# A change to a kernel

A Trainium2 kernel in raw Bass. Each change is traced through the code before it is run; then its result is given, and at the end why.

## The inputs

From the reference program:

~~~python
kernel_name = 'mk_gnn_resnorm_d2_gnn_r16_2f83c0'
~~~

The reference program's inputs, by name, type and shape:

~~~text
x: float32 [2500, 128]
src: int32 [82500]
dst: int32 [82500]
edge_attr_100: float32 [82500, 100]
edge_weight: float32 [82500]
L0_gnn_mlp_w1: float32 [6, 100, 128]
L0_gnn_mlp_b1: float32 [6, 128]
L0_gnn_mlp_w2: float32 [6, 128, 128]
L0_gnn_mlp_b2: float32 [6, 128]
L0_gnn_conv_w1: float32 [6, 128, 128]
L0_gnn_conv_w2: float32 [6, 128, 128]
L0_gnn_conv_b2: float32 [6, 128]
L0_gnn_lin_w: float32 [6, 128, 128]
L0_gnn_lin_b: float32 [6, 128]
L1_gnn_W1: float32 [3, 128, 128]
L1_gnn_b1: float32 [3, 128]
L1_gnn_W2: float32 [3, 128, 128]
L1_gnn_b2: float32 [3, 128]
L1_gnn_eps: float32 [3]
~~~

## The kernel

This version passes the check below. Parts that the changes do not touch are left out, as marked.

~~~python
import concourse.bass as bass
from concourse import mybir
from contextlib import ExitStack
import math
P = 128
N = 2500
E = 82500
F = 128
G = 100
L0 = 6
L1 = 3
TPG = 4
GE = TPG * P
M = 4
U = 24
J = U // M
NIT = 7
BLK = 125
BLOCKS = -(-N // BLK)
# ... lines 20 to 31 stand in the diff
BT = BG * TPG
NG = BG * L0 * NIT
EP = NG * GE
FAR = 4096
REC = 104
# ... lines 37 to 39 left out
COL_LOCAL, COL_DST, COL_CUT = 101, 102, 103
WIN, PWIN = 32, 128
KMAX = N // WIN + 1
CH = 512
NCH = -(-N // CH)
NP = NCH * CH
START_MAX = N
NCOL = N + WIN
# ... lines 48 to 59 stand in the diff
RANK_CHUNKS = [(b, min(b + RANK_BLOCKS, BLOCKS)) for b in range(0, BLOCKS, RANK_BLOCKS)]
# ... lines 61 to 64 left out
LN_EPS = 1e-5
EW_W1, EW_W2, EW_N = 0, F, 2 * F
ONES_ROW = 96
G1 = 112
NW_CW2, NW_LIN, NW_NEXT, NW_CB2, NW_LB, NW_N = 0, F, 2 * F, 3 * F, 3 * F + 1, 3 * F + 2
# ... lines 70 to 72 left out
def use_of(u):
    return u // M * (M - 1) + u % M - 1
def permuted(u):
    return u % M == 0
def gnn_program(nc, xT_d, srcc_d, dst_d, plan_d, ew_d, attr_d, rec_d, edge_w_d, b2_d, first_w_d, node_w_d, gin_w_d,
                ident_d, iota_d, out_d):
    f32, i32, bf16, i16 = mybir.dt.float32, mybir.dt.int32, mybir.dt.bfloat16, mybir.dt.int16
    ACT, ALU, AX = mybir.ActivationFunctionType, mybir.AluOpType, mybir.AxisListType
# ... lines 81 to 85 left out
    with ExitStack() as ctx:
        def sb(name, shape, dt=f32):
            return ctx.enter_context(nc.sbuf_tensor(name, shape, dt))
        def psum(name, n):
            return [ctx.enter_context(nc.psum_tensor(f"{name}{i}", [P, 512], f32)) for i in range(n)]
        def sem(name):
            return ctx.enter_context(nc.semaphore(name))
        def slot_sems(name, n=M):
            return [sem(f"{name}{i}") for i in range(n)]
        hT = sb("hT", [P, NP])
        aggT = sb("aggT", [P, AGG])
        ident_lane = sb("ident_lane", [P, P + 1])
        ident, lane = ident_lane[:, 0:P], ident_lane[:, P:P + 1]
        mean_mat = sb("mean_mat", [P, P])
# ... lines 100 to 104 left out
        early_now = sb("early_now", [P, NIT], i32)
        slack = sb("slack", [P, 1])
        sorted_dst = sb("sorted_dst", [P, 1])
# ... lines 108 to 113 stand in the diff
        eps1 = sb("eps1", [P, 1])
# ... lines 115 to 121 stand in the diff
        prel = sb("prel", [P, PT])
        pcut = sb("pcut", [P, PT])
# ... lines 124 to 130 stand in the diff
        span_i = sb("span_i", [P, 1], i32)
        span_s = sb("span_s", [P, 1], i32)
        passes = sb("passes", [P, 1], i32)
        counts = sb("counts", [P, NB + 1, NCOL], bf16)
        src_all = sb("src_all", [P, NG * TPG], i32)
# ... lines 136 to 139 left out
        TABLES, ALL = (4 * TPG + 5) * NG, (NB + 1) * NCOL // 2
# ... lines 141 to 143 left out
        rec, at = after(TABLES, RT * REC)
# ... lines 145 to 158 left out
        rec = rec.rearrange("p (t r) -> p t r", r=REC)
# ... lines 160 to 169 left out
        ones_mat = sb("ones_mat", [P, P], bf16)
# ... lines 171 to 176 left out
        most_edges = sb("most_edges", [P, NCH + 1])
        most_edges_i = sb("most_edges_i", [P, 1], i32)
        buffers = sb("buffers", [P, AS + 2, GE])
        attr = buffers[0:G1, 0:AS]
        select = buffers[:, AS:AS + 2]
        xT = buffers[:, 0:NCH, :].rearrange("p c n -> p (c n)")
# ... lines 183 to 185 left out
        src_f, block_f, limits = (spare[:, spare_at + i * RT:spare_at + i * RT + n] for i, n in
                                  enumerate((RT, RT, BLOCKS + 1)))
        tile_block = spare[:, 3 * GE + 64:3 * GE + 64 + PT]
        pends_all = spare[:, 5 * GE:5 * GE + 2 * PT]
        rows = sb("rows", [P, RS, GE])
        stage = rows[:, 0:NCH, :]
        plan = rows[:, NCH, 0:NG + NIT]
# ... lines 193 to 200 left out
        xc = sb("xc", [P, 2, GE])
        first_w = xc[:, 1, 0:F]
        ex_msg = sb("ex_msg", [P, 4, GE])
        ex, msg = ex_msg[:, 0:2, :], ex_msg[:, 2:4, :]
        stage_one, step_one = ex[:, 0, :], ex[:, 1, :]
        hid = sb("hid", [P, 3, GE])
        lg = msg
# ... lines 208 to 213 left out
        ps_h, ps_w, (ps_a, ps_g) = (psum(name, 2) for name in ("ps_h", "ps_w", "ps_a"))
        ps_turn = [ps_a, ps_g]
        ps_rank = ps_h + ps_w + ps_turn
# ... lines 217 to 222 stand in the diff
        ends_reduced, cosine_done, ready = sem("ends_reduced"), sem("cosine_done"), sem("ready")
        length_set, rec_in, perm_clear = sem("length_set"), sem("rec_in"), sem("perm_clear")
        buckets_set, rank_sum, rank_used = sem("buckets_set"), sem("rank_sum"), sem("rank_used")
        rec_set, scattered, pends_set, pends_reduced = (sem(s) for s in
# ... lines 227 to 236 left out
        attr_in, rows_in = slot_sems("attr_in", AS), slot_sems("rows_in", RS)
# ... lines 238 to 253 left out
        proj_done, proj_copied = sem("proj_done"), sem("proj_copied")
        n_prod1, n_clamp, n_exp, n_act, n_ssp, n_prod2 = (sem(s) for s in
            ("n_prod1", "n_clamp", "n_exp", "n_act", "n_ssp", "n_prod2"))
        turned, staged, rest_done = sem("turned"), sem("staged"), sem("rest_done")
# ... lines 258 to 265 stand in the diff
            ("each_idx", "each_rows", "each_hot", "each_agg", "each_add", "each_slice"))
        table_blocks = [bass.AP(tensor=t.tensor, offset=0, ap=[[F, P], [BLK * F, BLOCKS], [1, F]]) for t in table_d]
        table_rows = [t.rearrange("(c j p) f -> c p j f", j=CH // P, p=P) for t in table_d]
        def load_starts(engine, starts, first, most):
            return nc.values_load_multi_w_load_instructions(starts[0:1, bass.ds(first, TPG)], engines=(engine,),
                                                            min_val=0, max_val=most,
                                                            skip_runtime_bounds_check_because="clamped where written")[1]
        def load_start(engine, starts, at, most):
            return nc.values_load_multi_w_load_instructions(starts[0:1, bass.ds(at, 1)], engines=(engine,),
                                                            min_val=0, max_val=most,
                                                            skip_runtime_bounds_check_because="clamped where written")[1][0]
# ... lines 277 to 282 left out
            def did(self, op):
                op.then_inc(self.sem, 1)
                self.n += 1
            def sync(self):
                self.eng.wait_ge(self.sem, self.n)
        class Uses:
# ... lines 289 to 299 left out
            def value(self, u):
# ... lines 301 to 305 left out
            def wait_step(self, sem, u):
                self.eng.wait_ge(sem, self.reg(U, u + 1))
            def wait_permuted(self, sem, u):
                self.eng.wait_ge(sem, self.value(u))
            def wait_count(self, sem, j):
                self.eng.wait_ge(sem, self.reg(BG, j + 2))
            def wait_attr(self, u):
                self.eng.wait_ge(attr_in[u % AS], self.reg(J, u // M + 1, 16))
            def wait_select(self, u):
# ... lines 315 to 327 stand in the diff
            return min(CH, N - c * CH)
        def col(t, c):
            return t[:, c * CH:(c + 1) * CH]
        def load_early(eng, it, least=0):
            return eng.value_load(early_now[0:1, bass.ds(it, 1)], min_val=least, max_val=EARLY)
        def load_most_edges(eng):
            eng.wait_ge(counts_ready, 1)
# ... lines 335 to 421 left out
        def _(pool):
# ... lines 423 to 444 left out
            pool.partition_all_reduce(pends_all, pends, P, RMAX).then_inc(pends_reduced, 1)
            K = load_passes(pool)
            def gather(layer, half):
                pool.wait_ge(table_in, layer * (16 * NCH) + 16 * NCH)
                pool.sem_inc(gate, 1)
                with pool.Fori(0, K) as k:
                    for it in range(NIT):
                        uses = Uses(pool, layer * (K * NIT) + k * NIT + it)
                        for u in range(U):
# ... lines 454 to 463 stand in the diff
                                ).then_inc(rows_in[use % RS], 16)
            with pool.Fori(0, L0 // 2) as pair:
# ... lines 466 to 468 left out
            with pool.If(most > COUNT_MAX):
                with pool.Fori(0, L1) as g:
                    pool.wait_ge(table_in, g * (16 * NCH) + (L0 + 2) * (16 * NCH))
# ... lines 472 to 483 left out
        def _(pe):
# ... lines 485 to 488 left out
            def project(d, c, m, copied):
                pe.wait_ge(proj_copied, copied)
                for j in range(CH // P):
                    mm = pe.matmul(ps_t[d % 2][:, j * P:(j + 1) * P], hT[:, c * CH + j * P:c * CH + (j + 1) * P],
                                   m, start=True, stop=True)
                mm.then_inc(proj_done, 1)
# ... lines 495 to 565 left out
            def chunk_prod1(start, done):
                pe.wait_ge(proj_copied, done + (NCH + 1))
                pe.matmul(ps_t[0], node_w[:, NW_CW2:NW_CW2 + F], aggT[:, bass.ds(start, CH)],
                          start=True, stop=True).then_inc(n_prod1, 1)
# ... lines 570 to 579 left out
            def prime(layer):
# ... lines 581 to 583 left out
                for j in range(2):
                    for t in range(TPG):
                        mm = pe.matmul(ps_w[j][:, t * F:(t + 1) * F], ones_row[:, :], b2_row[:, :], start=(t == 0),
                                       stop=(t == TPG - 1), skip_group_check=True)
                mm.then_inc(primed, 1)
            def late_chunks(layer, first):
                pe.wait_ge(node_w_in, layer * 16 + 16)
                pe.wait_ge(add_done[(U - 1) % M], (layer + 1) * (K * (NIT * J)) + PRIME)
                for c in range(first, NCH + 2):
# ... lines 593 to 599 stand in the diff
                        pe.wait_ge(n_ssp, layer * NCH + d + 1)
                        if d >= first + 2:
                            pe.wait_ge(h_done, layer * NCH + d - 1)
                        pe.matmul(ps_w[d % 2][:, :], node_w[:, NW_LIN:NW_LIN + F], hid[:, d % 2, :],
                                  start=True, stop=True).then_inc(n_prod2, 1)
# ... lines 605 to 611 stand in the diff
                with pe.Fori(0, K) as k:
                    with pe.Fori(0, NIT) as it:
                        uses = Uses(pe, layer * (K * NIT) + k * NIT + it).ready(-1, -5)
                        early_step = load_early(pe, it)
                        for i in range(U):
# ... lines 617 to 635 left out
                            if i == 0:
                                with pe.If(early_step > 0):
                                    early = load_early(pe, it, 1)
# ... lines 639 to 645 stand in the diff
                    uses = Uses(pe, layer * (K * NIT) + k * NIT + (NIT - 1))
                    for i in range(U, U + 4):
                        if i - 2 < U:
                            second_product(uses, NIT - 1, i - 2, layer)
                        aggregate(uses, i - 4)
                with pe.If(load_early(pe, NIT - 1) > 0):
# ... lines 652 to 678 stand in the diff
                if c >= 2:
                    pe.wait_ge(n_act, (g + L0) * NCH + c - 1)
                pe.matmul(ps_h[c % 2][:, :], gin_w[:, GW_W1:GW_W1 + F], xc[:, c % 2, :],
                          start=True, stop=True).then_inc(n_prod1, 1)
            def gin_prod2(g, c):
                pe.wait_ge(n_act, (g + L0) * NCH + c + 1)
                if c >= 2:
                    pe.wait_ge(h_done, (g + L0) * NCH + c - 1)
                pe.matmul(ps_w[c % 2][:, :], gin_w[:, GW_W2:GW_W2 + F], hid[:, c % 2, :],
                          start=True, stop=True).then_inc(n_prod2, 1)
            def turn(g, c):
                if c >= 2 or not isinstance(g, int):
                    pe.wait_ge(staged, g * NCH + c - 1)
                for j in range(CH // P):
                    mm = pe.matmul(ps_turn[c % 2][:, j * P:(j + 1) * P], hT[:, c * CH + j * P:c * CH + (j + 1) * P],
# ... lines 694 to 726 left out
            with pe.Else():
# ... lines 728 to 731 left out
                with pe.Fori(0, L1) as g:
# ... lines 733 to 740 left out
                    for c in range(1, NCH + 1):
# ... lines 742 to 749 left out
                        if c < NCH:
                            sums(g, c, 2, range(NB // 2))
# ... lines 752 to 764 stand in the diff
        def _(act):
            act.preload_act_table_set("natural_log_exp_and_others")
            act.sem_inc(proj_copied, 2)
            for s in log_done + seeded + [picked_done]:
                act.sem_inc(s, PRIME)
            def store(rows_of_chunk, c, copies, half):
                def to(table):
                    act.wait_ge(proj_copied, copies + 2)
# ... lines 773 to 781 left out
            def project(table, d, c, half):
                act.wait_ge(proj_done, table * NCH + d + 1)
                act.copy(stage[:, c, :], ps_t[d % 2]).then_inc(proj_copied, 1)
                store(stage[:, c, :], c, table * NCH + d + 1, half)
# ... lines 786 to 804 left out
            def chunk_store(c, done, half):
                act.wait_ge(proj_done, done + NCH)
                act.wait_ge(table_in, (done + (NCH - 1)) * 16)
                act.copy(stage_one, ps_t[0]).then_inc(proj_copied, 1)
                store(stage_one, c, done + NCH, half)
# ... lines 810 to 817 left out
            def late_chunks(layer, first, next_half):
                for c in range(first, NCH + 2):
                    if c < NCH:
                        act.wait_ge(n_clamp, layer * NCH + c + 1)
                        act.activation(xc[:, c % 2, :], xc[:, c % 2, :], ACT.Exp).then_inc(n_exp, 1)
                        act.wait_ge(n_exp, layer * NCH + c + 1)
# ... lines 824 to 830 stand in the diff
                act.wait_ge(primed, layer + 1)
                act.copy(seed_rows[:, :], ps_w[0][:, 0:F]).then_inc(seed_kept, 1)
                act.wait_ge(seed_kept, layer + 1)
                with act.Fori(0, K) as k:
                    with act.Fori(0, NIT) as it:
# ... lines 836 to 838 left out
                        for u in range(U):
# ... lines 840 to 842 left out
# ... lines 843 to 849 stand in the diff
                            act.activation(xc[:, u % 2, :], xc[:, u % 2, :], ACT.Ln, bias=half_col[:, :]
# ... lines 851 to 864 left out
                act.wait_ge(proj_done, layer * NCH + 2 * NCH)
                act.wait_ge(h_kept, layer * NCH + NCH + 1)
                act.dma_start(node_w[:, :], node_w_d[bass.ds(layer + 1, 1)].rearrange("a p t -> (a p) t")
                              ).then_inc(node_w_in, 16)
            act.wait_ge(table_in, (L0 + 1) * NCH * 16)
            def layer_norm(r):
                for c in range(NCH + 3):
                    if c < NCH:
# ... lines 873 to 879 stand in the diff
                        if d >= 2:
                            act.wait_ge(ln_done, r * NCH + d - 1)
                        act.activation(ex[:, d % 2, :], ps_w[d % 2][:, :], ACT.Ln, bias=eps_col[:, :]
                                       ).then_inc(ln_log, 1)
                        act.wait_ge(ln_log, r * NCH + d + 1)
                        act.activation(ex[:, d % 2, :], ex[:, d % 2, :], ACT.Exp, scale=-0.5).then_inc(ln_inv, 1)
                    if c >= 3 and r == 0:
                        act.wait_ge(ln_done, c - 2)
                        act.copy(col(xT, c - 3), col(hT, c - 3)).then_inc(ln_keep, 1)
# ... lines 889 to 911 left out
            with act.Else():
                for c in range(NCH - 1):
                    keep_turned(0, c)
                with act.Fori(0, L1) as g:
# ... lines 916 to 926 left out
                    for c in range(NCH + 1):
# ... lines 928 to 931 left out
                        if c < NCH:
# ... lines 933 to 935 left out
                            act.copy(aggT[:, c * CH:c * CH + nodes_in(c)], ps_t[c % 2][:, 0:nodes_in(c)]
                                     ).then_inc(agg_in, 1)
                    keep_turned(g + 1, NCH - 2)
# ... lines 939 to 945 stand in the diff
                              stage[:, c, 0:full * F].rearrange("p (j f) -> p j f", f=F)).then_inc(out_done, 16)
                rest = min(N - c * CH, CH) - full * P
# ... lines 948 to 952 left out
        def _(dve):
# ... lines 954 to 979 left out
            bucket3 = bucket.rearrange("p (b t) -> p b t", t=RT)
            total3 = total.rearrange("p (b t) -> p b t", t=RT)
# ... lines 982 to 988 stand in the diff
            steps.sync()
            dve.tensor_tensor(bucket3, above3[:, 0:BLOCKS, :], above3[:, 1:BLOCKS + 1, :], ALU.subtract
                              ).then_inc(buckets_set, 1)
            steps.did(dve.tensor_reduce(block_f, above3[:, 1:BLOCKS, :].rearrange("p b t -> p t b"), AX.X, ALU.add))
            dve.tensor_scalar(cut[:, :], len_raw, 0.0, CUTOFF, ALU.max, ALU.min).then_inc(length_set, 1)
# ... lines 994 to 1034 left out
            dve.tensor_copy(pos_i, pos_f).then_inc(rec_set, 1)
# ... lines 1036 to 1038 left out
            steps.did(dve.tensor_tensor(cut[:, :], cut[:, :], len_raw, ALU.mult))
# ... lines 1040 to 1048 stand in the diff
                                        tile_start[:, 1:BLOCKS].unsqueeze(1).broadcast_to(after_start), ALU.is_ge))
# ... lines 1050 to 1055 stand in the diff
            steps.did(dve.tensor_scalar(src_part, src_all[:, :], LOW - 1, None, ALU.bitwise_and))
# ... lines 1057 to 1094 left out
            dve.wait_ge(select_set, NP_GROUPS)
            steps.did(dve.tensor_scalar(pbase_f[:, :], dst_read, -1.0, float(FAR), ALU.mult, ALU.add))
            steps.sync()
            dve.scalar_tensor_tensor(out=pends[:, PT:2 * PT], in0=dst_read, scalar=0.0, in1=pbase_f[:, :],
# ... lines 1099 to 1112 stand in the diff
                                               in1=sorted_dst[:, :], op0=ALU.is_lt, op1=ALU.mult))
# ... lines 1114 to 1142 left out
            def add_window(uses, u, it):
                if permuted(u):
# ... lines 1145 to 1147 left out
                    for t in range(TPG):
                        window = aggT[:, bass.ds(starts[t], PWIN)]
                        if t:
                            uses.wait_part(t - 1, u)
# ... lines 1152 to 1158 stand in the diff
                    dve.tensor_tensor(window, window, ps_a[:, 0:WIN], ALU.add).then_inc(add_done[u % M], 1)
            def message(uses, turn, it, u):
# ... lines 1161 to 1168 left out
                dve.tensor_tensor(msg[:, u % 2, :], ps_w[u % 2][:, :], gathered, ALU.mult).then_inc(msg_done[u % M], 1)
                if u % M == 1:
                    weigh(uses, u)
            def clear_shift(layer):
                dve.memset(shift[:, :], 0.0).then_inc(shift_set, 1)
# ... lines 1174 to 1180 stand in the diff
                dve.tensor_scalar(pbase_i[:, PAD:PAD + PT], pbase_f[:, :], pshift[:, :], float(START_MAX), ALU.add,
                                  ALU.min).then_inc(win_set, 1)
                dve.tensor_scalar(shift[:, :], shift[:, :], float(WIN), None, ALU.add).then_inc(win_set, 1)
            def window_ready(turn):
                dve.wait_ge(win_set, turn * 6 + 6)
            def count_slices_now(b, n):
                rel_in, below, inside = (in_window[:, j, :] for j in range(3))
                dve.tensor_copy(rel_count[:, :], rel[:, bass.ds(b * BT, BT)]).then_inc(count_slices, 1)
# ... lines 1189 to 1200 left out
            def count_hot(uses, q, n):
# ... lines 1202 to 1208 left out
                dve.tensor_scalar(low_hot[:, q % 2, :], iota[:, 0:LOW], low_count[:, q:q + 1], None, ALU.is_equal)
# ... lines 1210 to 1223 stand in the diff
                dve.tensor_copy(pcut_now[:, :], pcut[:, bass.ds(pfirst, J * TPG)]).then_inc(slices_set, 1)
                dve.wait_ge(slices_set, n * 4 + 4)
            def chunk_clamp(done):
                dve.wait_ge(n_prod1, done)
                dve.tensor_scalar(step_one, ps_t[0], node_w[:, NW_CB2:NW_CB2 + 1], XCLAMP, ALU.add, ALU.min
                                  ).then_inc(n_clamp, 1)
            def chunk_ssp(done):
                dve.wait_ge(n_act, done)
                dve.scalar_tensor_tensor(out=step_one, in0=ps_t[0], scalar=cb2_ln2[:, :],
                                         in1=step_one, op0=ALU.add, op1=ALU.max).then_inc(n_ssp, 1)
            def chunk_h(start, done):
                dve.wait_ge(n_prod2, done)
                dve.wait_ge(h_kept, done)
                for out, signal in ((step_one, h_done), (hT[:, bass.ds(start, CH)], h_kept)):
                    dve.scalar_tensor_tensor(out=out, in0=ps_t[1], scalar=node_w[:, NW_LB:NW_LB + 1],
                                             in1=hT[:, bass.ds(start, CH)], op0=ALU.add, op1=ALU.add
                                             ).then_inc(signal, 1)
# ... lines 1241 to 1243 left out
            def late_chunks(layer, first):
                for c in range(first, NCH + 2):
# ... lines 1246 to 1249 left out
                    if first + 1 <= c <= NCH:
                        d = c - 1
                        dve.wait_ge(n_act, layer * NCH + d + 1)
                        dve.scalar_tensor_tensor(out=hid[:, d % 2, :], in0=ps_h[d % 2][:, :], scalar=cb2_ln2[:, :],
# ... lines 1254 to 1260 stand in the diff
                dve.sem_inc(h_kept, NCH - first)
            with dve.Fori(0, L0) as layer:
# ... lines 1263 to 1266 left out
                with dve.Fori(0, K) as k:
# ... lines 1268 to 1271 left out
                    with dve.Fori(0, NIT) as it:
# ... lines 1273 to 1278 left out
                        for i in range(U):
# ... lines 1280 to 1298 left out
                                    chunk_ssp(layer * NCH + load_early(dve, it, 1))
# ... lines 1300 to 1306 stand in the diff
                                count_slices_now(counted, n)
# ... lines 1308 to 1321 left out
                after_edges(layer)
# ... lines 1323 to 1363 stand in the diff
                dve.tensor_scalar(eps1[:, :], gin_w[:, GW_EPS:GW_EPS + 1], 1.0, None, ALU.add).then_inc(eps1_set, 1)
            def gin_z(g, c):
                dve.wait_ge(eps1_set, g + 1)
                dve.wait_ge(agg_in, g * NCH + c + 3)
                if c >= 2:
                    dve.wait_ge(n_prod1, (g + L0) * NCH + c - 1)
                dve.scalar_tensor_tensor(out=xc[:, c % 2, :], in0=col(hT, c), scalar=eps1[:, :],
                                         in1=col(aggT, c), op0=ALU.mult, op1=ALU.add).then_inc(z_done, 1)
# ... lines 1372 to 1376 left out
            with dve.If(most > COUNT_MAX):
                with dve.Fori(0, L1) as g:
                    set_eps1(g)
                    dve.memset(aggT[:, :], 0.0).then_inc(agg_clear, 1)
                    clear_shift(g + L0)
                    with dve.Fori(0, K) as k:
                        dve.wait_ge(eps1_set, g + 1)
                        dve.wait_ge(agg_clear, g + (L0 + 1))
                        dve.wait_ge(shift_set, g + (L0 + 1))
# ... lines 1386 to 1392 stand in the diff
                            dve.wait_ge(each_slice, n + 1)
# ... lines 1394 to 1405 left out
            with dve.Else():
                with dve.Fori(0, L1) as g:
                    for c in range(NCH + 1):
# ... lines 1409 to 1412 left out
                        if c >= 1:
                            dve.wait_ge(mid_done, g * NCH + c)
                            dve.tensor_tensor(col(lo, c - 1), stage[:, c - 1, :],
                                              col(mid, c - 1), ALU.subtract).then_inc(lo_done, 1)
                    set_eps1(g)
                    for c in range(NCH):
                        gin_z(g, c)
# ... lines 1420 to 1426 stand in the diff
           L1_gnn_W1, L1_gnn_b1, L1_gnn_W2, L1_gnn_b2, L1_gnn_eps):
    import numpy as np
# ... lines 1429 to 1432 left out
    def padded(a, n, value=0):
# ... lines 1434 to 1436 left out
    xT = np.ascontiguousarray(padded(arr(x), NP).T)
    src_c = by_column(padded(arr(src), EP))
    dst_c = by_column(padded(arr(dst), EP, N))
    ew_c = by_column(padded(arr(edge_weight), EP))
# ... lines 1441 to 1451 stand in the diff
    w1[:, ONES_ROW] = arr(L0_gnn_mlp_b1)
    w1[:, ONES_ROW + 1:G + 1] = arr(L0_gnn_mlp_w1)[:, ONES_ROW:]
    edge_w = np.concatenate([w1, arr(L0_gnn_mlp_w2)], axis=2)
    first_w = np.ascontiguousarray(arr(L0_gnn_conv_w1)[0])
    next_w = np.roll(arr(L0_gnn_conv_w1), -1, axis=0)
    edge_w = np.concatenate([edge_w, edge_w[:1]])
    b2_row = np.ascontiguousarray(arr(L0_gnn_mlp_b2)[:, None, :])
    b2_row = np.concatenate([b2_row, b2_row[:1]])
    node_w = np.concatenate([arr(L0_gnn_conv_w2), arr(L0_gnn_lin_w), next_w, arr(L0_gnn_conv_b2)[:, :, None],
                             arr(L0_gnn_lin_b)[:, :, None]], axis=2)
    node_w = np.concatenate([node_w, node_w[:1]])
# ... lines 1463 to 1465 left out
    ident = np.concatenate([np.eye(P, dtype=np.float32), np.arange(P, dtype=np.float32)[:, None]], axis=1)
# ... lines 1467 to 1477 left out
~~~

## The check

Each version is built for the chip and then run in the instruction-level simulator with its race detector on. The run must end, and the outputs must be finite and agree with the reference within bounds. A version can fail by a data race, a semaphore race, a deadlock, NaN or inf, wrong values, a read of memory that it has not written, or a refusal by the build. The simulator fills memory that was never written with NaN and refuses most reads of bytes that still belong to an earlier tile. The race detector takes semaphore waits and drains, with what follows from them, as order. Queue order serves between TensorE's matmuls and transposes, except in the row-tile case below; on another engine it does not order a compute instruction's write after an earlier compute instruction's read, whatever the distance. It also counts as data races, when nothing orders them, two engines on one PSUM bank and 32-partition quadrant, reads included; two matmuls from different row tiles of one tiling mode into one bank and quadrant; and two Pool instructions in which different Q7 cores both read or both write the same 16 partitions, the cores being counted from each operand's start partition. A wait on an engine's compute instruction covers its earlier compute instructions. Most reads of SBUF or PSUM bytes last written under another tensor's name are refused, padding included.

## Change 1, to the kernel above

~~~diff
--- before.py
+++ after.py
@@ -20,12 +20,9 @@
 NP_GROUPS = NIT * J
 NQ_GROUPS = NIT * J * (M - 1)
 REAL = -(-E // GE)
-FIRST = REAL - NQ_GROUPS
-RT, PT = FIRST * TPG, NP_GROUPS * TPG
+QT, PT = NQ_GROUPS * TPG, NP_GROUPS * TPG
+RT = -(-(E - QT * P) // (2 * P)) * 2
 assert RT + BLOCKS <= PT
-LAST_TILES = -(-(E - (REAL - 1) * GE) // P)
-LAST_USE = (REAL - FIRST - 1) - (NIT - 1) * J * (M - 1)
-assert LAST_USE == J * (M - 1) - 1
 AS, RS = M, 6
 assert J * (M - 1) % RS == 0
 BG = -(-REAL // (L0 * NIT))
@@ -48,12 +45,11 @@
 AGG = N + PWIN
 NB = NP // P
 PAD = 2 * TPG
+LEAD = M
 PRIME = 2
-ORDER = [2, 3, 0, 1, 4]
-EARLY_AT = [4, 6]
+EARLY_AT = [3, 5, 6]
 EARLY = len(EARLY_AT)
 ADD_LAG = 6
-EARLY_FROM = 2 * CH
 COUNT_MAX = 255
 LOW = P
 RANK_BLOCKS = 3
@@ -108,6 +104,7 @@
         edge_w = sb("edge_w", [P, EW_N])
         b2_row = sb("b2_row", [1, F])
         seed_rows = sb("seed_rows", [P, F])
+        centring = edge_w[:, 0:P]
         node_w = sb("node_w", [P, NW_N])
         cb2_ln2 = sb("cb2_ln2", [P, 1])
         gin_w = node_w[:, 0:GW_N]
@@ -115,7 +112,7 @@
         rel = sb("rel", [P, NG * TPG])
         cut = sb("cut", [P, NG * TPG])
         base_f = sb("base_f", [P, NG])
-        base_i = sb("base_i", [P, NG], i32)
+        base_i = sb("base_i", [P, LEAD + NG], i32)
         pbase_f = sb("pbase_f", [P, PT])
         pbase_i = sb("pbase_i", [P, PAD + PT], i32)
         block_i = sb("block_i", [P, PAD + PT], i32)
@@ -124,7 +121,6 @@
         shift = sb("shift", [P, 1])
         pshift = sb("pshift", [P, 1])
         pspan_max = sb("pspan_max", [P, 1])
-        pdst_max = sb("pdst_max", [P, 1])
         pspan_i = sb("pspan_i", [P, 1], i32)
         pspan_s = sb("pspan_s", [P, 1], i32)
         span_max = sb("span_max", [P, 1])
@@ -217,6 +213,7 @@
         ps_pair = ctx.enter_context(nc.psum_tensor("ps_pair", [P, 1024], f32))
         ps_t = [ps_pair[:, 0:512], ps_pair[:, 512:1024]]
         ps_c = ps_pair[:, 0:(NB + 1) * WIN]
+        ps_dev = [t[:, :] for t in ps_h] + ps_t
         dst_in, first_in, plan_in, consts_in, consts_set = (sem(s) for s in
             ("dst_in", "first_in", "plan_in", "consts_in", "consts_set"))
         pre, ends_set, bases_set = sem("pre"), sem("ends_set"), sem("bases_set")
@@ -258,8 +255,9 @@
         out_prod, out_copied = sem("out_prod"), sem("out_copied")
         x_in, h_kept = sem("x_in"), sem("h_kept")
         h_done, agg_clear, z_done = sem("h_done"), sem("agg_clear"), sem("z_done")
-        ln_sum, ln_mean, ln_dev, ln_sq, ln_var, ln_newton, ln_log, ln_inv, ln_done, ln_keep = (sem(s) for s in
-            ("ln_sum", "ln_mean", "ln_dev", "ln_sq", "ln_var", "ln_newton", "ln_log", "ln_inv", "ln_done", "ln_keep"))
+        centring_set = sem("centring_set")
+        ln_dev, ln_sq, ln_var, ln_newton, ln_log, ln_inv, ln_done, ln_keep = (sem(s) for s in
+            ("ln_dev", "ln_sq", "ln_var", "ln_newton", "ln_log", "ln_inv", "ln_done", "ln_keep"))
         out_done = sem("out_done")
         gate = sem("gate")
         each_idx, each_rows, each_hot, each_agg, each_add, each_slice = (sem(s) for s in
@@ -315,13 +313,8 @@
                 self.eng.wait_ge(select_in[u // M % 2], self.reg(J // 2, u // M // 2 + 1, 16))
         def wait_rows(eng, done, it, u):
             use = use_of(u)
-            skipped = 16 * (TPG - LAST_TILES) if use % RS == LAST_USE % RS else 0
             each = J * (M - 1) // RS * TPG * 16
-            value, landed = done * (NIT * each - skipped) + it * each, (use // RS + 1) * (TPG * 16)
-            if use == LAST_USE:
-                assert isinstance(it, int)
-                landed -= skipped
-            eng.wait_ge(rows_in[use % RS], eng.snap(value + landed))
+            eng.wait_ge(rows_in[use % RS], eng.snap((done * NIT + it) * each + (use // RS + 1) * (TPG * 16)))
         def tiles_at(i):
             return [q for q in range(BT) if COUNT_STEP[q] == i]
         def nodes_in(c):
@@ -454,10 +447,10 @@
                             if permuted(u):
                                 continue
                             use = use_of(u)
-                            g = FIRST + it * (J * (M - 1)) + use
+                            g = it * (J * (M - 1)) + use
                             uses.wait(msg_done, u - 2 * M)
                             pool.sem_inc(gate, 1)
-                            for t in range(TPG if g < REAL - 1 else LAST_TILES):
+                            for t in range(TPG):
                                 pool.indirect_dma_start(
                                     out=rows[:, use % RS, t * F:(t + 1) * F], out_offset=None, in_=table_d[half][:, :],
                                     in_offset=bass.IndirectOffsetOnAxis(ap=src_all[:, g * TPG + t:g * TPG + t + 1], axis=0),
@@ -593,7 +586,7 @@
                     if c < NCH:
                         if c >= first + 2:
                             pe.wait_ge(n_ssp, layer * NCH + c - 1)
-                        pe.matmul(ps_h[c % 2][:, :], node_w[:, NW_CW2:NW_CW2 + F], col(aggT, ORDER[c]),
+                        pe.matmul(ps_h[c % 2][:, :], node_w[:, NW_CW2:NW_CW2 + F], col(aggT, c),
                                   start=True, stop=True).then_inc(n_prod1, 1)
                     d = c - 1
                     if first <= d < NCH:
@@ -605,7 +598,7 @@
                     d = c - 2
                     if d >= first:
                         pe.wait_ge(h_done, layer * NCH + d + 1)
-                        project(d, ORDER[d], node_w[:, NW_NEXT:NW_NEXT + F], layer * NCH + NCH + d + 1)
+                        project(d, d, node_w[:, NW_NEXT:NW_NEXT + F], layer * NCH + NCH + d + 1)
             pe.wait_ge(early_set, 1)
             with pe.Fori(0, L0) as layer:
                 prime(layer)
@@ -639,7 +632,7 @@
                                     pe.wait_ge(node_w_in, layer * 16 + 16)
                                     uses.wait(add_done, -1 - ADD_LAG)
                                     uses.wait_count(count_added, -1)
-                                    chunk_prod1(pe.snap(early * CH + (EARLY_FROM - CH)), layer * NCH + early)
+                                    chunk_prod1(pe.snap(early * CH - CH), layer * NCH + early)
                             if i == 2:
                                 with pe.If(early_step > 0):
                                     chunk_prod2(layer * NCH + load_early(pe, it, 1))
@@ -652,27 +645,39 @@
                     late_chunks(layer, EARLY)
                 with pe.Else():
                     late_chunks(layer, 0)
-            def layer_norm(r):
-                for c in range(NCH + 1):
-                    if c < NCH:
-                        pe.wait_ge(ln_sum, r * NCH + c + 1)
-                        if c >= 2:
-                            pe.wait_ge(ln_dev, r * NCH + c - 1)
-                        pe.matmul(ps_h[c % 2][:, :], mean_mat[:, :], col(hT, c), start=True, stop=True
-                                  ).then_inc(ln_mean, 1)
-                    if c >= 1:
-                        d = c - 1
-                        pe.wait_ge(ln_sq, r * NCH + d + 1)
-                        if d >= 2:
-                            pe.wait_ge(ln_done, r * NCH + d - 1)
-                        pe.matmul(ps_w[d % 2][:, :], mean_mat[:, :], lg[:, d % 2, :], start=True, stop=True
-                                  ).then_inc(ln_var, 1)
-            pe.wait_ge(proj_copied, (L0 + 1) * NCH + 2)
-            for c in range(NCH):
+            def centre(r, c):
+                pe.wait_ge(h_done, (r * L1 + L0) * NCH - (NCH - 1 - c) * r)
+                if c >= len(ps_dev):
+                    pe.wait_ge(ln_done, r * NCH + c + 1 - len(ps_dev))
+                pe.matmul(ps_dev[c % len(ps_dev)], centring, col(hT, c), start=True, stop=False)
+                pe.matmul(ps_dev[c % len(ps_dev)], centring, col(xT, c), start=False, stop=True).then_inc(ln_dev, 1)
+            def variance(r, c):
+                pe.wait_ge(ln_sq, r * NCH + c + 1)
+                if r:
+                    pe.wait_ge(h_done, (r * L1 + L0) * NCH)
+                if c >= 2:
+                    pe.wait_ge(ln_done, r * NCH + c - 1)
+                pe.matmul(ps_w[c % 2][:, :], mean_mat[:, :], lg[:, c % 2, :], start=True, stop=True).then_inc(ln_var, 1)
+            def sum_counts(c):
                 if c >= 2:
                     pe.wait_ge(total_seen, c - 1)
-                pe.matmul(ps_t[c % 2][:, 0:nodes_in(c)], ones_mat[:, :], counts[:, NB, c * CH:c * CH + nodes_in(c)],
+                pe.matmul(ps_turn[c % 2][:, 0:nodes_in(c)], ones_mat[:, :], counts[:, NB, c * CH:c * CH + nodes_in(c)],
                           start=True, stop=True).then_inc(total_summed, 1)
+            def layer_norm(r):
+                centre(r, 0)
+                centre(r, 1)
+                if r == 0:
+                    sum_counts(0)
+                    sum_counts(1)
+                for c in range(NCH):
+                    variance(r, c)
+                    for n in ((2, 3), (4,))[c] if r == 0 and c < 2 else ():
+                        sum_counts(n)
+                    if c + 2 < NCH:
+                        centre(r, c + 2)
+            pe.wait_ge(x_in, 16)
+            pe.wait_ge(centring_set, 1)
+            pe.wait_ge(proj_copied, (L0 + 1) * NCH + 2)
             layer_norm(0)
             def gin_prod1(g, c):
                 pe.wait_ge(z_done, g * NCH + c + 1)
@@ -752,13 +757,14 @@
                             pe.wait_ge(h_done, (g + L0) * NCH + c)
                             turn(g + 1, c - 1)
                             sums(g, c, 2, range(NB // 2, NB))
+            pe.wait_ge(ln_keep, NCH)
             layer_norm(1)
             for c in range(NCH):
                 pe.wait_ge(ln_done, NCH + c + 1)
                 if c >= 2:
                     pe.wait_ge(out_copied, c - 1)
                 for j in range(CH // P):
-                    mm = pe.matmul(ps_t[c % 2][:, j * P:(j + 1) * P], hT[:, c * CH + j * P:c * CH + (j + 1) * P],
+                    mm = pe.matmul(ps_turn[c % 2][:, j * P:(j + 1) * P], hT[:, c * CH + j * P:c * CH + (j + 1) * P],
                                    ident[:, :], start=True, stop=True)
                 mm.then_inc(out_prod, 1)
         @block.scalar
@@ -824,7 +830,7 @@
                         act.activation(lg[:, c % 2, :], xc[:, c % 2, :], ACT.Ln, bias=half_col[:, :], scale=0.5
                                        ).then_inc(n_act, 1)
                     if c >= first + 2:
-                        project(layer + 1, c - 2, ORDER[c - 2], next_half)
+                        project(layer + 1, c - 2, c - 2, next_half)
             act.wait_ge(early_set, 1)
             with act.Fori(0, L0) as layer:
                 next_half = act.snap((layer + 1) & 1)
@@ -843,7 +849,7 @@
                             if u == 3:
                                 with act.If(early_step > 0):
                                     early = load_early(act, it, 1)
-                                    chunk_store(act.snap(early + (EARLY_FROM // CH - 1)), layer * NCH + early, next_half)
+                                    chunk_store(act.snap(early - 1), layer * NCH + early, next_half)
                             uses.wait(mm1_done, u)
                             act.activation(xc[:, u % 2, :], ps_h[u % 2][:, :], ACT.Exp).then_inc(exp_done, 1)
                             uses.wait_step(exp_done, u)
@@ -873,7 +879,7 @@
                         act.wait_ge(ln_dev, r * NCH + c + 1)
                         if c >= 2:
                             act.wait_ge(ln_var, r * NCH + c - 1)
-                        act.activation(lg[:, c % 2, :], col(hT, c), ACT.Square).then_inc(ln_sq, 1)
+                        act.activation(lg[:, c % 2, :], ps_dev[c % len(ps_dev)], ACT.Square).then_inc(ln_sq, 1)
                     if 1 <= c <= NCH:
                         d = c - 1
                         act.wait_ge(ln_var, r * NCH + d + 1)
@@ -939,7 +945,7 @@
             layer_norm(1)
             for c in range(NCH):
                 act.wait_ge(out_prod, c + 1)
-                act.copy(stage[:, c, :], ps_t[c % 2]).then_inc(out_copied, 1)
+                act.copy(stage[:, c, :], ps_turn[c % 2][:, :]).then_inc(out_copied, 1)
                 act.wait_ge(out_copied, c + 1)
                 full = min((N - c * CH) // P, CH // P)
                 act.dma_start(out_d[c * CH:c * CH + full * P, :].rearrange("(j p) f -> p j f", p=P),
@@ -982,7 +988,7 @@
             running3 = running.rearrange("p (b t) -> p b t", t=RT)
             dve.tensor_scalar(limits, iota[:, 0:BLOCKS + 1], float(BLK), None, ALU.mult)
             dve.tensor_scalar(upper, iota[:, 0:P], lane, None, ALU.is_le)
-            steps.did(dve.tensor_copy(src_f, src_all[:, 0:RT]))
+            steps.did(dve.tensor_copy(src_f, src_all[:, QT:QT + RT]))
             steps.sync()
             steps.did(dve.tensor_tensor(above3, src_f.unsqueeze(1).broadcast_to([P, BLOCKS + 1, RT]),
                                         limits.unsqueeze(2).broadcast_to([P, BLOCKS + 1, RT]), ALU.is_ge))
@@ -1040,9 +1046,9 @@
             dve.wait_ge(rec_in, 16 * REC_LOADS)
             steps.did(dve.scalar_tensor_tensor(out=rec[:, :, COL_LOCAL], in0=block_f, scalar=-float(BLK), in1=src_f,
                                                op0=ALU.mult, op1=ALU.add))
-            steps.did(dve.tensor_scalar(rec[:, :, COL_DST], dst_f[:, 0:RT], 1.0, None, ALU.add))
-            steps.sync()
-            dve.tensor_copy(rec[:, :, COL_CUT], cut[:, 0:RT]).then_inc(rec_set, 1)
+            steps.did(dve.tensor_scalar(rec[:, :, COL_DST], dst_f[:, QT:QT + RT], 1.0, None, ALU.add))
+            steps.sync()
+            dve.tensor_copy(rec[:, :, COL_CUT], cut[:, QT:QT + RT]).then_inc(rec_set, 1)
             after_start = [P, PT, BLOCKS - 1]
             tile_after3 = tile_after.rearrange("p (t b) -> p t b", b=BLOCKS - 1)
             steps.did(dve.tensor_tensor(tile_after3, iota[:, 0:PT].unsqueeze(2).broadcast_to(after_start),
@@ -1050,6 +1056,7 @@
             steps.sync()
             dve.memset(block_i[:, 0:PAD], 0.0)
             dve.memset(pbase_i[:, 0:PAD], 0.0)
+            dve.memset(base_i[:, 0:LEAD], 0.0)
             steps.did(dve.tensor_reduce(tile_block, tile_after3, AX.X, ALU.add))
             steps.sync()
             steps.did(dve.tensor_scalar(block_i[:, PAD:PAD + PT], tile_block, float(F), None, ALU.mult))
@@ -1099,14 +1106,11 @@
                                      op0=ALU.is_gt, op1=ALU.mult).then_inc(pends_set, 1)
             dve.wait_ge(pends_reduced, 1)
             steps.did(dve.tensor_scalar(pbase_f[:, :], pends_all[:, PT:2 * PT], -1.0, float(FAR - 1), ALU.mult, ALU.add))
-            steps.did(dve.tensor_reduce(pdst_max[:, :], pends_all[:, 0:PT], AX.X, ALU.max))
             steps.did(dve.tensor_tensor(pends_all[:, PT:2 * PT], pends_all[:, 0:PT], pends_all[:, PT:2 * PT], ALU.add))
             steps.sync()
             steps.did(dve.scalar_tensor_tensor(out=prel[:, :], in0=dst_read, scalar=-1.0, in1=pbase_f[:, :],
                                                op0=ALU.add, op1=ALU.subtract))
             steps.did(dve.tensor_reduce(pspan_max[:, :], pends_all[:, PT:2 * PT], AX.X, ALU.max))
-            steps.did(dve.scalar_tensor_tensor(out=sorted_dst[:, :], in0=pdst_max[:, :], scalar=float(EARLY_FROM),
-                                               in1=sorted_dst[:, :], op0=ALU.is_le, op1=ALU.mult))
             steps.sync()
             steps.did(dve.tensor_scalar(pspan_i[:, :], pspan_max[:, :], -float(FAR), None, ALU.add))
             steps.did(dve.scalar_tensor_tensor(out=sorted_dst[:, :], in0=pspan_max[:, :], scalar=float(FAR + PWIN),
@@ -1152,7 +1156,7 @@
                         dve.tensor_tensor(window, window, ps_a[:, t * PWIN:(t + 1) * PWIN], ALU.add
                                           ).then_inc(part_added[t] if t < TPG - 1 else add_done[u % M], 1)
                 else:
-                    start = load_start(mybir.EngineType.DVE, base_i, it * (J * (M - 1)) + (use_of(u) + FIRST), START_MAX)
+                    start = load_start(mybir.EngineType.DVE, base_i, it * (J * (M - 1)) + (use_of(u) + LEAD), START_MAX)
                     window = aggT[:, bass.ds(start, WIN)]
                     uses.wait(agg_done, u)
                     uses.wait(add_done, u - 1)
@@ -1174,7 +1178,7 @@
             def window_starts(turn):
                 dve.tensor_scalar(win_now[:, :], iota[:, 0:WIN], shift[:, :], None, ALU.add).then_inc(win_set, 1)
                 dve.tensor_scalar(pshift[:, :], shift[:, :], float(PWIN // WIN), None, ALU.mult).then_inc(win_set, 1)
-                dve.tensor_scalar(base_i[:, :], base_f[:, :], shift[:, :], float(START_MAX), ALU.add, ALU.min
+                dve.tensor_scalar(base_i[:, LEAD:LEAD + NG], base_f[:, :], shift[:, :], float(START_MAX), ALU.add, ALU.min
                                   ).then_inc(win_set, 1)
                 dve.wait_ge(win_set, turn * 6 + 3)
                 dve.tensor_scalar(pwin_now[:, :], iota[:, 0:PWIN], pshift[:, :], None, ALU.add).then_inc(win_set, 1)
@@ -1210,14 +1214,14 @@
                 dve.tensor_scalar(pair_hot[:, q % 2, :], iota[:, 1:NB * WIN + 1], pair_count[:, q:q + 1], None,
                                   ALU.is_equal).then_inc(tile_hot[q % TPG], 1)
             def add_counts(uses, j, b):
-                start = load_start(mybir.EngineType.DVE, base_i, b * BG + j, START_MAX)
+                start = load_start(mybir.EngineType.DVE, base_i, b * BG + (j + LEAD), START_MAX)
                 window = counts[:, :, bass.ds(start, WIN)]
                 uses.wait_count(tile_counted[TPG - 1], j)
                 uses.wait_count(count_added, j - 1)
                 dve.tensor_tensor(window, window, ps_c.rearrange("p (b w) -> p b w", w=WIN), ALU.add
                                   ).then_inc(count_added, 1)
             def iteration_slices(it, n):
-                first, pfirst = it * ((U - J) * TPG) + RT, it * (J * TPG)
+                first, pfirst = it * ((U - J) * TPG), it * (J * TPG)
                 dve.tensor_copy(rel_now[:, :], rel[:, bass.ds(first, (U - J) * TPG)]).then_inc(slices_set, 1)
                 dve.tensor_copy(cut_now[:, :], cut[:, bass.ds(first, (U - J) * TPG)]).then_inc(slices_set, 1)
                 dve.tensor_copy(prel_now[:, :], prel[:, bass.ds(pfirst, J * TPG)]).then_inc(slices_set, 1)
@@ -1254,7 +1258,7 @@
                                                  in1=lg[:, d % 2, :], op0=ALU.add, op1=ALU.max).then_inc(n_ssp, 1)
                     if c >= first + 2:
                         d = c - 2
-                        h = col(hT, ORDER[d])
+                        h = col(hT, d)
                         dve.wait_ge(n_prod2, layer * NCH + d + 1)
                         dve.scalar_tensor_tensor(out=h, in0=ps_w[d % 2][:, :], scalar=node_w[:, NW_LB:NW_LB + 1], in1=h,
                                                  op0=ALU.add, op1=ALU.add).then_inc(h_done, 1)
@@ -1300,7 +1304,7 @@
                             if i == 2:
                                 with dve.If(early_step > 0):
                                     early = load_early(dve, it, 1)
-                                    chunk_h(dve.snap(early * CH + (EARLY_FROM - CH)), layer * NCH + early)
+                                    chunk_h(dve.snap(early * CH - CH), layer * NCH + early)
                                 window_ready(layer * K + k)
                                 uses.wait(msg_done, -1)
                                 iteration_slices(it, n)
@@ -1323,41 +1327,29 @@
                 with dve.If(layer < L0 - 1):
                     dve.memset(aggT[:, :], 0.0).then_inc(agg_clear, 1)
             def layer_norm(r):
-                for c in range(NCH + 2):
-                    if c == 0:
-                        dve.tensor_tensor(col(hT, 0), col(hT, 0), col(xT, 0), ALU.add).then_inc(ln_sum, 1)
-                    if c + 1 < NCH:
-                        dve.tensor_tensor(col(hT, c + 1), col(hT, c + 1), col(xT, c + 1), ALU.add).then_inc(ln_sum, 1)
-                    if c < NCH:
-                        dve.wait_ge(ln_mean, r * NCH + c + 1)
-                        dve.tensor_tensor(col(hT, c), col(hT, c), ps_h[c % 2][:, :], ALU.subtract
-                                          ).then_inc(ln_dev, 1)
-                    if c >= 2:
-                        d = c - 2
-                        dve.wait_ge(ln_inv, r * NCH + d + 1)
-                        y, v, step = ex[:, d % 2, :], ps_w[d % 2][:, :], xc[:, d % 2, :]
-                        for n, (out, in0, scalar, op, other) in enumerate((
-                                (step, v, LN_EPS, ALU.add, y),
-                                (step, step, -0.5, ALU.mult, y),
-                                (step, step, 1.5, ALU.add, y))):
-                            if n:
-                                dve.wait_ge(ln_newton, (r * NCH + d) * 3 + n)
-                            dve.scalar_tensor_tensor(out=out, in0=in0, scalar=scalar, in1=other, op0=op, op1=ALU.mult
-                                                     ).then_inc(ln_newton, 1)
-                        dve.wait_ge(ln_newton, (r * NCH + d) * 3 + 3)
-                        dve.tensor_tensor(col(hT, d), col(hT, d), step, ALU.mult).then_inc(ln_done, 1)
+                for d in range(NCH):
+                    dve.wait_ge(ln_inv, r * NCH + d + 1)
+                    y, v, step = ex[:, d % 2, :], ps_w[d % 2][:, :], xc[:, d % 2, :]
+                    for n, (out, in0, scalar, op, other) in enumerate((
+                            (step, v, LN_EPS, ALU.add, y),
+                            (step, step, -0.5, ALU.mult, y),
+                            (step, step, 1.5, ALU.add, y))):
+                        if n:
+                            dve.wait_ge(ln_newton, (r * NCH + d) * 3 + n)
+                        dve.scalar_tensor_tensor(out=out, in0=in0, scalar=scalar, in1=other, op0=op, op1=ALU.mult
+                                                 ).then_inc(ln_newton, 1)
+                    dve.wait_ge(ln_newton, (r * NCH + d) * 3 + 3)
+                    dve.tensor_tensor(col(hT, d), ps_dev[d % len(ps_dev)], step, ALU.mult).then_inc(ln_done, 1)
+            dve.tensor_tensor(centring, ident, mean_mat[:, :], ALU.subtract).then_inc(centring_set, 1)
             for c in range(NCH):
                 dve.wait_ge(total_summed, c + 1)
-                dve.tensor_reduce(most_edges[:, c:c + 1], ps_t[c % 2][:, 0:nodes_in(c)], AX.X, ALU.max
+                dve.tensor_reduce(most_edges[:, c:c + 1], ps_turn[c % 2][:, 0:nodes_in(c)], AX.X, ALU.max
                                   ).then_inc(total_seen, 1)
             dve.wait_ge(total_seen, NCH)
             steps.did(dve.tensor_reduce(most_edges[:, NCH:NCH + 1], most_edges[:, 0:NCH], AX.X, ALU.max))
             steps.sync()
             dve.tensor_scalar(most_edges_i[:, :], most_edges[:, NCH:NCH + 1], 1.0 / WIN, float(COUNT_MAX + 1), ALU.mult,
                               ALU.min).then_inc(counts_ready, 1)
-            dve.wait_ge(x_in, 16)
-            dve.wait_ge(h_kept, L0 * NCH + 1)
-            dve.wait_ge(proj_done, (L0 + 1) * NCH)
             layer_norm(0)
             def set_eps1(g):
                 dve.wait_ge(gin_w_in, g * 16 + 16)
@@ -1386,7 +1378,7 @@
                         window_starts((g + L0) * K + k)
                         with dve.Fori(0, EACH) as t:
                             n = dve.snap(g * (K * EACH) + k * EACH + t)
-                            start = dve.value_load(base_i[0:1, bass.ds(t >> 2, 1)], min_val=0, max_val=START_MAX)
+                            start = dve.value_load(base_i[0:1, bass.ds((t >> 2) + LEAD, 1)], min_val=0, max_val=START_MAX)
                             window_ready((g + L0) * K + k)
                             dve.wait_ge(each_add, n + 1)
                             dve.tensor_copy(each_rel[:, :], rel[:, bass.ds(t, 1)]).then_inc(each_slice, 1)
@@ -1420,7 +1412,6 @@
                         gin_h(g, c)
                     dve.wait_ge(h_done, (g + L0 + 1) * NCH)
                     dve.sem_inc(gin_w_free, 1)
-            dve.wait_ge(ln_keep, NCH)
             layer_norm(1)
 def kernel(x, src, dst, edge_attr_100, edge_weight, L0_gnn_mlp_w1, L0_gnn_mlp_b1, L0_gnn_mlp_w2, L0_gnn_mlp_b2,
            L0_gnn_conv_w1, L0_gnn_conv_w2, L0_gnn_conv_b2, L0_gnn_lin_w, L0_gnn_lin_b,
@@ -1441,11 +1432,11 @@
     attr = padded(arr(edge_attr_100), REAL * GE)
     attr = np.concatenate([attr[:, :ONES_ROW], np.ones((REAL * GE, 1), np.float32), attr[:, ONES_ROW:],
                            np.zeros((REAL * GE, G1 - G - 1), np.float32)], axis=1)
-    rec = np.ascontiguousarray(attr[:FIRST * GE, :REC].reshape(RT, P, REC).transpose(1, 0, 2))
-    attr = np.ascontiguousarray(attr[FIRST * GE:].reshape(REAL - FIRST, GE, G1).transpose(0, 2, 1))
+    rec = np.ascontiguousarray(attr[QT * P:(QT + RT) * P, :REC].reshape(RT, P, REC).transpose(1, 0, 2))
+    attr = np.ascontiguousarray(attr[:NQ_GROUPS * GE].reshape(NQ_GROUPS, GE, G1).transpose(0, 2, 1))
     plan = np.zeros((P, NG + NIT), np.float32)
     for c, it in enumerate(EARLY_AT):
-        plan[:, FIRST + it * (J * (M - 1)) + use_of(-ADD_LAG):NG] = EARLY_FROM + (c + 1) * CH
+        plan[:, it * (J * (M - 1)) + use_of(-ADD_LAG):NG] = (c + 1) * CH
         plan[:, NG + it] = c + 1
     w1 = np.zeros((L0, P, F), np.float32)
     w1[:, :ONES_ROW] = arr(L0_gnn_mlp_w1)[:, :ONES_ROW]
~~~

### Trace

1. The hunks in order.
- Constants: QT=504 is new, PT=168 stays and RT is redefined; FIRST, LAST_TILES and LAST_USE go. LEAD=4, EARLY_AT=[3,5,6]; ORDER and EARLY_FROM go.
- `centring = edge_w[:, 0:P]` is a new view. `base_i` grows by LEAD columns. `pdst_max` goes.
- `ps_dev` lists the banks of `ps_h` and `ps_t`. Semaphore `centring_set` is new; `ln_sum` and `ln_mean` go.
- `wait_rows` loses its short last group; the gather index drops FIRST.
- Late and early chunks use the natural order, starting at column 0.
- PE layer norm becomes `centre`, `variance` and `sum_counts`; the totals move to `ps_turn`, as do the output turns.
- ACT squares from `ps_dev`; its output copy reads `ps_turn`.
- DVE setup takes columns QT:QT+RT, clears LEAD columns and drops the `pdst_max` test; its layer norm shrinks, it writes `centring`, and three waits go.
- Host: `rec` takes the tail, `attr` the head, and the plan is renumbered.

2. Sizes. REAL=162, NQ_GROUPS=126, QT=504. E-504*128=17988, and ceil(17988/256)*2=142=RT. RT+BLOCKS=162, which is at most PT=168. The `rec` rows are 64512..82687, inside 82944. Columns 504..645 are inside NG*TPG=672. All shapes reshape evenly.

3. Do the 188 padding edges now in the permuted part do harm? They have src 0 and dst 2500, so block 0 takes them after its real edges. Destinations run to 2499, so a tile's span does not jump. `AGG = N + PWIN` holds columns past 2500, and those columns are never stored as output. An empty tile gets base 4095, clamped to 2500. Harmless.

4. Gather counts. Each q group gives four increments of 16. J*(M-1)=18, and 18 over RS=6 is 3 uses per slot per trip, so `each`=192. For trip 0, use 17 waits 3*64=192; trip 1, use 0 waits 256. The removed `skipped` matches the removed short gather, since every q group is now full.

5. Can later adds touch an early chunk? `use_of(-6)` is -2*3+2-1=-5. For it=3 the plan starts at group 49, edge 25088, about node 760 at 33 edges per node, against 512. For it=5, group 85 gives about 1318 against 1024; for it=6, group 103 gives about 1598 against 1536. The plan slice runs to NG, so original groups 126 onward, the permuted edges, carry 1536 too. That replaces the `pdst_max` test. Starts are early*CH-CH = 0, 512, 1024; the late part begins at chunk 3.

6. Negative uses in `add_window`. The index is `it * 18 + use_of(u) + LEAD`. With u=-5 it is -4+4=0 on trip 0; with u=-6 it would be -1. The calling line and any guard are left out (lines 1280 to 1298), so this stays a doubt and not a finding. Prints of `aggregate(uses, i - 4)` allow a lag of 5 or 6. The clearing of four columns gives the pad a writer.

7. Banks in `centre`. For r=0, PE waits `h_done` 30 and `proj_copied` 32, so readers of `ps_h` and `ps_t` are past. Chunks 0..3 use four separate banks; chunk 4 reuses `ps_h[0]` after `ln_done` 1, when both the Square and the final multiply have read it. The pair start=True, stop=False then start=False, stop=True sits in one bank with nothing between, so the sum is right. Each DVE operation here has at most one PSUM input.

8. Does the interleave hang? PE issues centre 0, 1, totals 0, 1, variance 0, totals 2, 3, centre 2, variance 1, total 4, centre 3, variance 2. DVE reduces all five totals first. Total 4 waits `total_seen` 3, and variance 1 needs only ACT's second Square. Variance 2 then waits `ln_done` 1, which DVE reaches after the totals. The order progresses. For r=1, `h_done` waits are 41..45, `ln_keep` 5 precedes them, and chunk 4 waits `ln_done` 6.

9. The removed DVE waits. `x_in` moves to PE, which now reads xT. `proj_done` protected PE's projection reads of hT; DVE's first hT write now follows `ln_inv`, which chains through ACT to later PE matmuls, so the projection is covered. The early write of hT signals `h_kept`, but the last `h_done` comes later on DVE and covers it.

10. The new write of `centring`. The line is `dve.tensor_tensor(centring, ident, mean_mat[:, :], ALU.subtract).then_inc(centring_set, 1)`, straight after the layer loop. PE's reads of edge_w in layer 5 precede the last `n_prod2`, which DVE waited for. What else writes those bytes? The host has `edge_w = np.concatenate([edge_w, edge_w[:1]])`, a seventh entry, as does `node_w`, whose load of `layer + 1` is printed inside the loop. The seventh entry is loaded only if layer 5 also loads edge_w for a layer 6.

11. Is that last load ordered before the DVE write? A weight load is waited for by PE at the next layer's start; the printed pattern is `pe.wait_ge(node_w_in, layer * 16 + 16)`, which in layer 5 covers the sixth load only. No layer 6 would consume a seventh edge_w load. The hunks add no wait between the DVE loop and the `centring` write; the printed waits that do precede it name `n_prod2`, `h_done`-type signals and the like, none of a DMA into edge_w. The Trainium skill's page on DMA says a transfer is known to have landed only by its full completion semaphore, and queue placement gives no substitute. So the DMA's write and DVE's write overlap in edge_w[:, 0:128] unordered. The line issuing the load is left out.

12. Does a later wait repair it? `pe.wait_ge(centring_set, 1)` orders PE behind DVE. PE's `x_in` wait concerns another transfer. If the load landed last, the centring matrix would be weights and values would be wrong; unordered, the detector meets the race first.

13. Weighing. Counts, banks, plan and layer-norm interleave close. The strongest fault is the write of `centring` over edge_w while the surplus reload has no printed consumer; the index of step 6 is a lesser doubt that could be out of bounds. Since the issuing line is unseen, the forecast is a data race, with real room for a pass.

Verdict before the run: it fails with a data race (chance of passing: 40 in 100).

### Result

The version passed the check.

## Why change 1 passed

A near version failed with a data race:

~~~text
PsumBankConflict: PSUM bank conflict (core 0): DVE READ(ps_pair) and the earlier PE WRITE(ps_pair) both use PSUM bank 7, partitions 0-31, and nothing orders them: the earlier instruction is PE instruction #13743 and engine DVE is only synchronized with PE instructions through #13734.
Prior Instruction I-7294 :  PE Matmult out=[dt.float32@ps_pair_set+896:[[1024, 128], [1, 128]]] in=[dt.float32@ident_lane_set:[[129, 128], [1, 128]], dt.float32@hT_set+896:[[2560, 128], [1, 128]]] start_tensor_calc=True stop_tensor_calc=True tile_size=(128, 128) tile_position=(0, 0)  update:S[out_prod]++1
[cut]
~~~

From that version to this one:

~~~diff
--- before.py
+++ after.py
@@ -765,5 +765,5 @@
                     pe.wait_ge(out_copied, c - 1)
                 for j in range(CH // P):
-                    mm = pe.matmul(ps_t[c % 2][:, j * P:(j + 1) * P], hT[:, c * CH + j * P:c * CH + (j + 1) * P],
+                    mm = pe.matmul(ps_turn[c % 2][:, j * P:(j + 1) * P], hT[:, c * CH + j * P:c * CH + (j + 1) * P],
                                    ident[:, :], start=True, stop=True)
                 mm.then_inc(out_prod, 1)
@@ -946,5 +946,5 @@
             for c in range(NCH):
                 act.wait_ge(out_prod, c + 1)
-                act.copy(stage[:, c, :], ps_t[c % 2]).then_inc(out_copied, 1)
+                act.copy(stage[:, c, :], ps_turn[c % 2][:, :]).then_inc(out_copied, 1)
                 act.wait_ge(out_copied, c + 1)
                 full = min((N - c * CH) // P, CH // P)
~~~

The new layer norm keeps its centred values in PSUM to the end: DVE's last multiply reads `ps_dev[d % len(ps_dev)]`, so chunk 3 sits in `ps_t[1]`, the upper half of `ps_pair`.

PE can reach the output loop before that read. Its last waits on DVE's multiplies are in `centre(1, 4)`, for `ln_done` 6, and `variance(1, 4)`, for `ln_done` 8. They cover chunks 0 to 2 only. Output chunk 1 then waits for `ln_done` 7, already met.

The near version wrote that chunk's transposes to `ps_t[1]`. The message fits: the prior Matmult writes `ps_pair` at +896 from `hT` at +896, which is c=1, j=3, while DVE reads bank 7 and is synchronized only through #13734, before #13743. The DVE read is likely chunk 3's multiply, since the DVE instruction is cut.

This version writes `ps_turn[c % 2]` and ACT copies from there. `ps_turn` is `ps_a` and `ps_g`, in neither `ps_dev` nor the `ps_w` banks of `variance`. Reuse from c=2 waits for `out_copied`.

The rule, from the message and the PSUM page of the Trainium skill, is that two engines must not touch one bank and quadrant unordered. In the passing kernel DVE subtracted into `hT` and its last multiply read only SBUF, so no centred chunk remained in `ps_t`.

On a chip. No chip run of this version is shown, and a pass in the simulator leaves that open.

The trace in hindsight. The forecast was wrong. Step 11 turned a surplus `edge_w` row on the host and the printed `node_w` load into a race on `centring`, though no line issuing or awaiting an `edge_w` load is printed. It said itself that the issuing line is left out, then step 13 ranked the guess first. The run reported no such race.

No step visited the bank risk of the output loop. Step 7 stopped at `centre`; only step 1 listed `ps_turn[c % 2][:, j * P:(j + 1) * P]`. Comparing the last reader of `ps_dev[3]` with PE's final `ln_done` waits of 6 and 8 shows why `ps_t` could no longer take those transposes, and that `ps_turn` can.

Step 6's index -1 was left as a doubt; the passing run met no fault there. Step 7 gave PE's `proj_copied` wait as 32; `(L0 + 1) * NCH + 2` is 37, and its conclusion stands. Step 1 counted three removed DVE waits, but a fourth, `dve.wait_ge(ln_keep, NCH)`, goes too and moves to PE. The other counts checked, 142 tiles, 188 padding edges, 192 per trip and waits 41 to 45, recount correctly.

To carry over. When a change leaves intermediate values in PSUM until a later engine's last read, list the next writer of each such bank and check that its waits cover that read, or that it uses other banks. A transfer inferred from host data alone supports a doubt, not a finding.
